# A change to a kernel

A Trainium2 kernel in raw Bass. Each change is traced through the code before it is run; then its result is given, and at the end why.

## The inputs

From the reference program:

~~~python
kernel_name = 'mk_seq_postln_d2_jaxref_r8_02b5e2'
~~~

The reference program's inputs, by name, type and shape:

~~~text
L0_attn_x: float32 [4, 256, 256]
L0_attn_wq: float32 [256, 256]
L0_attn_wk: float32 [256, 256]
L0_attn_wv: float32 [256, 256]
L0_attn_wo: float32 [256, 256]
L0_attn_fq1_w: float32 [16, 16]
L0_attn_fq1_b: float32 [16]
L0_attn_fq2_w: float32 [16, 16]
L0_attn_fq2_b: float32 [16]
L0_attn_fk1_w: float32 [16, 16]
L0_attn_fk1_b: float32 [16]
L0_attn_fk2_w: float32 [16, 16]
L0_attn_fk2_b: float32 [16]
L0_attn_norm_w: float32 [16]
L0_ffn_W_gate: float32 [16, 256]
L0_ffn_W_qkv: float32 [768, 256]
L1_attn_qkv_w: float32 [6144, 256]
L1_attn_out_w: float32 [256, 2048]
L1_attn_gate_w: float32 [2048, 256]
L1_attn_norm_w: float32 [2048]
L1_ffn_norm1_w: float32 [256]
L1_ffn_norm2_w: float32 [256]
L1_ffn_wq: float32 [256, 2048]
L1_ffn_wk: float32 [256, 512]
L1_ffn_wv: float32 [256, 512]
L1_ffn_wo: float32 [2048, 256]
L1_ffn_gate_w: float32 [256, 8]
L1_ffn_w1: float32 [8, 256, 512]
L1_ffn_w3: float32 [8, 256, 512]
L1_ffn_w2: float32 [8, 512, 256]
~~~

## The kernel

This version passes the check below. Parts that the changes do not touch are left out, as marked.

~~~python
from contextlib import ExitStack
import numpy as np
import concourse.bass as bass
from concourse import mybir
F32 = mybir.dt.float32
F32R = mybir.dt.float32r
BF16 = mybir.dt.bfloat16
ALU = mybir.AluOpType
ACT = mybir.ActivationFunctionType
X = mybir.AxisListType.X
P = 128
LEAD = 8
EPS = 1e-5
BATCH, SEQ, D = 4, 256, 256
TOK = BATCH * SEQ
NT = TOK // P
KD = D // P
TPB = SEQ // P
CAUSAL = 384
H0, HD0 = 16, 16
H1, HD1 = 32, 64
PAIRS = H1 // 2
HQ, HKV, HDQ = 16, 4, 128
GROUP = HQ // HKV
# ... lines 25 to 31 left out
class Core:
    def __init__(self, nc, dram, out, ctx):
        self.nc, self.dram, self.out, self.ctx = nc, dram, out, ctx
        self.ps = ctx.enter_context(nc.psum_tensor("ps", [P, 8, 512], F32))
# ... lines 36 to 52 left out
        self.xT = self.tile(ctx, "xT", [P, KD, TOK])
        self.xTh = self.tile(ctx, "xTh", [P, KD, TOK], F32R)
        self.xTl = self.tile(ctx, "xTl", [P, KD, TOK], F32R)
    def tile(self, ctx, name, shape, dt=F32):
        return ctx.enter_context(self.nc.sbuf_tensor(name, shape, dt))
    def sems(self, ctx, prefix, names):
        return [self.ctx.enter_context(self.nc.semaphore(f"{prefix}_{n}")) for n in names.split()]
# ... lines 60 to 64 left out
def need(eng, sem, value):
    if value > 0:
        eng.wait_ge(sem, value)
# ... lines 68 to 74 left out
def split_product(pe, out, wh, wl, xh, xl, ks):
    passes = [(wh, xl), (wl, xh), (wh, xh)]
    n = 0
    for k in ks:
        for w, x in passes:
            mm = pe.matmul(out, w(k), x(k), start=(n == 0), stop=(n == 3 * len(ks) - 1))
            n += 1
    return mm
# ... lines 83 to 85 left out
def layer0_linear_attention(c):
    nc, ps = c.nc, c.ps
# ... lines 88 to 90 left out
    with ExitStack() as ctx:
        def sb(name, shape, dt=F32):
            return c.tile(ctx, "a_" + name, shape, dt)
        w = sb("w", [P, 3, KD, D])
        wh = sb("wh", [P, 3, KD, D], F32R)
        wl = sb("wl", [P, 3, KD, D], F32R)
# ... lines 97 to 107 left out
        s_m = sb("s_m", [P, 8, CAUSAL])
# ... lines 109 to 120 left out
        zeroed, next_in, next_hi = c.sems(ctx, "a", "zeroed next_in next_hi")
# ... lines 122 to 146 left out
        def _(dve):
# ... lines 148 to 167 left out
            with dve.Fori(0, BATCH // SLOTS) as i:
# ... lines 169 to 204 left out
                def add(u):
# ... lines 206 to 381 left out
def normalise(c, tag, src, dst, rms=False, turned=None, weight=None, store=False, following=None, rms_too=None):
    nc, ps = c.nc, c.ps
    with ExitStack() as ctx:
        def sb(name, shape, dt=F32):
            return c.tile(ctx, f"{tag}_{name}", shape, dt)
# ... lines 387 to 417 left out
        def _(dve):
# ... lines 419 to 432 left out
            if rms_too is not None:
# ... lines 434 to 438 left out
                dve.tensor_scalar(rstd2[:], var[:], EPS, None, ALU.add).then_inc(var_ready, 1)
# ... lines 440 to 444 left out
                for t in range(NT):
                    dve.tensor_scalar(rms_too[:, t, :], src[:, t, :], mv[:, t, 0:1], var[:, t:t + 1], ALU.subtract, ALU.mult).then_inc(n_ready, 1)
            for t in range(NT if rms_too is None else 0):
                if rms:
                    dve.tensor_scalar(dst[:, t, :], src[:, t, :], rstd[:, t:t + 1], None, ALU.mult).then_inc(n_ready, 1)
                else:
                    dve.tensor_scalar(dst[:, t, :], src[:, t, :], mv[:, t, 0:1], rstd[:, t:t + 1], ALU.subtract, ALU.mult).then_inc(n_ready, 1)
            if turned in ("split", "both"):
                for n in range(4):
                    half, k = n // 2, n % 2
                    dve.wait_ge(hi_ready, so["hi_ready"] + n + 1)
                    cols = slice(half * 512, (half + 1) * 512)
                    if weight is None:
                        dve.tensor_tensor(c.xTl[:, k, cols], ps[:, n, :], c.xTh[:, k, cols].bitcast(F32), ALU.subtract).then_inc(lo_ready, 1)
                    else:
                        dve.scalar_tensor_tensor(c.xTl[:, k, cols], ps[:, n, :], wcol[:, k:k + 1], c.xTh[:, k, cols].bitcast(F32),
                                                 ALU.mult, ALU.subtract).then_inc(lo_ready, 1)
# ... lines 462 to 505 left out
def layer0_gated_attention(c, following):
    nc, ps = c.nc, c.ps
# ... lines 508 to 512 left out
    with ExitStack() as ctx:
        def sb(name, shape, dt=F32):
            return c.tile(ctx, "g_" + name, shape, dt)
        wh, wl = c.wh_gated, c.wl_gated
# ... lines 517 to 534 left out
        pool_sems = (padded,) = c.sems(ctx, "g", "padded")
        pe_sems = z_ps, lg_ps, kv_ps, q_ps, kT_ps, s_ps, t_ps, pv_ps, o_turned = c.sems(
            ctx, "g", "z_ps lg_ps kv_ps q_ps kT_ps s_ps t_ps pv_ps o_turned")
        dve_sems = z_ready, picked_ps, k_ready, copied, nm_ready, pT_ready, rs_ready, o_scaled, kT_copied, chain = c.sems(
            ctx, "g", "z_ready picked_ps k_ready copied nm_ready pT_ready rs_ready o_scaled kT_copied chain")
        act_sems = z_copied, e_ready, q_ready, kT_ready, p_ready, o_ready = c.sems(ctx, "g", "z_copied e_ready q_ready kT_ready p_ready o_ready")
# ... lines 541 to 556 left out
        def _(dve):
# ... lines 558 to 560 left out
            nmax, esum, emax, erec, top, first = (gstat[:, n] for n in range(6))
# ... lines 562 to 566 left out
            dve.tensor_tensor(z, logits, wide(nmax), ALU.add).then_inc(z_ready, 1)
# ... lines 568 to 573 left out
            link(dve.scalar_tensor_tensor(cand, eq, -16.0, c.iota.unsqueeze(1).broadcast_to((P, NT, H0)), ALU.mult, ALU.add))
            link(dve.tensor_reduce(first, cand, X, ALU.min))
            link(dve.tensor_tensor(one_hot, cand, wide(first), ALU.is_equal))
            link(dve.tensor_tensor(top_hot, one_hot, wide(top), ALU.mult))
            dve.wait_ge(padded, LEAD + 3)
            for t in range(NT):
                dve.wait_ge(kv_ps, LEAD + t + 1)
                kv = ps[:, 5 + t % 3, :].rearrange("p (a h d) -> p a h d", a=2, h=H0)
                dve.tensor_tensor(picked[:, 0], kv[:, 0], one_hot[:, t, :].unsqueeze(2).broadcast_to((P, H0, HD0)), ALU.mult)
                dve.tensor_tensor(picked[:, 1], kv[:, 1], top_hot[:, t, :].unsqueeze(2).broadcast_to((P, H0, HD0)), ALU.mult).then_inc(picked_ps, 1)
                dve.wait_ge(picked_ps, LEAD + t + 1)
                dve.tensor_reduce(v_pad[:, t, 0:HD0], picked[:, 1].rearrange("p h d -> p d h"), X, ALU.add)
                link(dve.tensor_reduce(k_tok[:, t, :], picked[:, 0].rearrange("p h d -> p d h"), X, ALU.add))
                for par in range(2):
                    dst = k_pad[:, t, par, :].rearrange("p (g r) -> p g r", g=4)[:, :, par * HD0:(par + 1) * HD0]
                    dve.tensor_copy(dst, k_tok[:, t, :].unsqueeze(1).broadcast_to((P, 4, HD0))).then_inc(k_ready, 1)
            dve.wait_ge(padded, LEAD + 4)
            for n in range(4):
                half, par = n // 2, n % 2
                dve.wait_ge(kT_ps, LEAD + n + 1)
                for g in range(2, 4) if half else ():
                    rows = slice(32 * g, 32 * g + 32)
                    dve.tensor_copy(k_rows[rows, 2 * g + par, half * 512:(half + 1) * 512], ps[rows, 1 + n, :]).then_inc(kT_copied, 1)
            with dve.Fori(0, BATCH // SLOTS) as i:
                dve.wait_ge(pv_ps, LEAD + QUADS * i)
                for u in range(SLOTS):
                    s = SLOTS * i + u
                    dve.tensor_scalar(q_T[:, u], q_all[:, :, bass.ds(s * SEQ, SEQ)], 1.0, None, ALU.mult)
                    dve.tensor_scalar(v_seq[:, u], v_pad[:, bass.ds(s * TPB, TPB), :], 1.0, None, ALU.mult).then_inc(copied, 1)
                for n in range(ITEMS + 9):
                    if n < ITEMS:
# ... lines 605 to 607 left out
                        dve.tensor_reduce(neg_max[:, n % 4, 1:2], ps[:, n % 3, P:CAUSAL], X, ALU.max, negate=True).then_inc(nm_ready, 1)
                    m = n - 3
                    if 0 <= m < ITEMS:
                        dve.wait_ge(t_ps, LEAD + ITEMS * i + m + 1)
                        dve.wait_ge(pv_ps, LEAD + QUADS * i + m // 4 - 1)
                        dve.tensor_copy(probsT[:, m % 8, :], ps[:, 3 + m % 2, 0:CAUSAL]).then_inc(pT_ready, 1)
                    for u in range(SLOTS):
                        for t, at in enumerate((22, 24)):
                            if n == H0 * u + at:
                                seq = TPB * (SLOTS * i + u) + t
# ... lines 618 to 621 left out
                                dve.tensor_tensor(o_tok[:, t], turned[:, :, 0:HD0], rsum[:, t, :].unsqueeze(2).broadcast_to((P, H0, HD0)), ALU.mult).then_inc(o_scaled, 1)
                                dve.wait_ge(o_scaled, LEAD + seq + 1)
                                tile = bass.ds(seq, 1)
                                dve.tensor_tensor(c.y[:, tile, :], o_tok[:, t].rearrange("p h d -> p (h d)").unsqueeze(1), c.x[:, tile, :], ALU.add)
        @block.scalar
        def _(act):
# ... lines 628 to 637 left out
            for n in range(4):
                half, par = n // 2, n % 2
                act.wait_ge(kT_ps, LEAD + n + 1)
                for g in range(2 if half else 4):
                    rows = slice(32 * g, 32 * g + 32)
                    act.activation(k_rows[rows, 2 * g + par, half * 512:(half + 1) * 512], ps[rows, 1 + n, :], ACT.Copy).then_inc(kT_ready, 1)
            with act.Fori(0, BATCH // SLOTS) as i:
                act.activation(table[:], c.iota[:, 0:1], ACT.Exp)
                for n in range(ITEMS + 5):
                    if n < ITEMS:
                        act.wait_ge(nm_ready, LEAD + ITEMS * i + n + 1)
                        act.wait_ge(t_ps, LEAD + ITEMS * i + n - 3)
                        for b, cols in enumerate((slice(0, P), slice(P, CAUSAL))):
                            ex = act.activation(probs[:, n % 4, cols], ps[:, n % 3, cols], ACT.Exp, bias=neg_max[:, n % 4, b:b + 1])
                        ex.then_inc(p_ready, 1)
                    for u in range(SLOTS):
                        for half, at in enumerate((12, 20)):
                            if n == H0 * u + at:
                                act.wait_ge(pv_ps, LEAD + QUADS * i + 4 * u + 2 * half + 2)
                                act.wait_ge(o_turned, LEAD + TPB * (SLOTS * i + u))
                                act.activation(o_sb[:, half, :], ps[:, 6 + half, :], ACT.Copy).then_inc(o_ready, 1)
        @block.tensor
        def _(pe):
            give_lead(pe, pe_sems)
            for n in range(2):
                half = slice(n * 512, (n + 1) * 512)
                split_product(pe, ps[0:H0, 5 + n, :], lambda k: wh[:, k, QKV:], lambda k: wl[:, k, QKV:],
                              lambda k: c.xTh[:, k, half], lambda k: c.xTl[:, k, half], range(KD)).then_inc(z_ps, 1)
            for n in range(4):
# ... lines 667 to 671 left out
                m, half = n // 2, slice(n % 2 * 512, (n % 2 + 1) * 512)
                split_product(pe, ps[:, 1 + n, :], lambda k: wh[:, k, m * P:(m + 1) * P], lambda k: wl[:, k, m * P:(m + 1) * P],
                              lambda k: c.xTh[:, k, half], lambda k: c.xTl[:, k, half], range(KD)).then_inc(q_ps, 1)
            for t in range(NT):
                tok = slice(t * P, (t + 1) * P)
                if t >= 3:
                    pe.wait_ge(picked_ps, LEAD + t - 2)
                split_product(pe, ps[:, 5 + t % 3, :], lambda k: c.xTh[:, k, tok], lambda k: c.xTl[:, k, tok],
                              lambda k: wh[:, k, D:QKV], lambda k: wl[:, k, D:QKV], range(KD)).then_inc(kv_ps, 1)
# ... lines 681 to 694 left out
            with pe.Fori(0, BATCH // SLOTS) as i:
                def scores(n):
# ... lines 697 to 702 left out
                    pe.matmul(bank[:, 0:CAUSAL], c.ident16[:], c.neg16[:], start=True, stop=False)
                    pe.matmul(bank[:, 0:P], q_T[:, u, m, 0:P], rows[:, bass.ds((SLOTS * i + u) * SEQ, P)], start=False, stop=False)
                    pe.matmul(bank[:, P:CAUSAL], q_T[:, u, m, P:SEQ], rows[:, bass.ds((SLOTS * i + u) * SEQ, SEQ)], start=False, stop=True).then_inc(s_ps, 1)
# ... lines 706 to 711 left out
                def values(quad):
# ... lines 713 to 719 left out
                    for q in range(4):
                        mm = pe.matmul(out[PAD * q:PAD * (q + 1), P:SEQ], v_seq[:, u, 1, :], probsT[:, (4 * quad + q) % 8, SEQ:CAUSAL],
                                       start=False, stop=True)
                    mm.then_inc(pv_ps, 1)
                def turn_outputs(u, t):
                    pe.wait_ge(o_ready, LEAD + 2 * (SLOTS * i + u) + 2)
                    pe.wait_ge(o_scaled, LEAD + TPB * (SLOTS * i + u) + t)
# ... lines 727 to 738 left out
                        if n - H0 * u in (21, 23):
                            turn_outputs(u, (n - H0 * u - 21) // 2)
class DecayWeights:
    PROJ = KD * 4 * P
    def __init__(self, c, ctx):
        def sb(name, shape, dt=F32):
            return c.tile(ctx, "d_" + name, shape, dt)
        self.c = c
# ... lines 747 to 770 stand in the diff
        qk = self.projections(self.stage[:, 0:self.PROJ], slice(0, 2 * P))
        wh, wl = self.wh[:, :, 0:2 * P], self.wl[:, :, 0:2 * P]
        pool.wait_ge(self.qk_in, 16 * (n + 1))
# ... lines 774 to 788 stand in the diff
        pool.tensor_tensor(self.wo[:], wo, norm_w, ALU.mult).then_inc(self.o_scaled, 1)
        pool.wait_ge(self.o_scaled, n + 1)
        pool.tensor_tensor(self.wo_hi[:], self.wo[:], self.nought[:].broadcast_to((P, D)), ALU.add).then_inc(self.o_high, 1)
        pool.wait_ge(self.o_high, n + 1)
# ... lines 793 to 805 stand in the diff
    HALF = TOK // 2
    STEPS = 2 * PAIRS
# ... lines 808 to 820 stand in the diff
        sq_sum = sb("sq_sum", [P, TOK])
        gated = sb("gated", [P, HALF])
        gated_hi = sb("gated_hi", [P, HALF], F32R)
        gated_lo = sb("gated_lo", [P, HALF], F32R)
        ones = sb("ones", [P, 1])
        stat = sb("stat", [P, 3, NT])
        first_keys = k_T[:].rearrange("p (b n) -> p b n", b=2)[:, :, 0:P]
        (decay_in,) = c.sems(ctx, "d", "decay_in")
        qk_ps, v_ps, g_ps, s_ps, pv_ps, op_ps, ss_ps = c.sems(ctx, "d", "qk_ps v_ps g_ps s_ps pv_ps op_ps ss_ps")
        sm_ready, og_ready, out_lo, qk_lo, var_ready, rs_ready = c.sems(ctx, "d", "sm_ready og_ready out_lo qk_lo var_ready rs_ready")
        qk_out, v_out, g_out, out_hi, qk_hi, sq_ready, acc_out, sd_ready = c.sems(ctx, "d", "qk_out v_out g_out out_hi qk_hi sq_ready acc_out sd_ready")
        sq_added, zeros = c.sems(ctx, "d", "sq_added zeros")
        block = ctx.enter_context(nc.Block())
        GATE_OF, VALUES_OF = 7, 6
        @block.sync
# ... lines 836 to 843 stand in the diff
                    sp.dma_start(decay[:], c.dram["decay"][(s + 1) % PAIRS]).then_inc(decay_in, 16)
# ... lines 845 to 854 stand in the diff
            pool.memset(sq_sum[:], 0.0).then_inc(zeros, 1)
            pool.wait_ge(zeros, 2)
            pool.wait_ge(qk_ps, 2)
            pre.split_qk(pool, 1)
# ... lines 859 to 871 stand in the diff
        @block.vector
        def _(dve):
            def low_queries(s):
                dve.wait_ge(qk_hi, 2 * s + 1)
                dve.tensor_tensor(q_lo, q_T[:], q_hi.bitcast(F32), ALU.subtract).then_inc(qk_lo, 1)
            def low_keys(s):
                dve.wait_ge(qk_hi, 2 * s + 2)
                dve.tensor_tensor(k_lo, first_keys, k_hi.bitcast(F32), ALU.subtract).then_inc(qk_lo, 1)
            def mask(s, b):
                dve.wait_ge(s_ps, 2 * s + b + 1)
                if b == 0:
                    dve.wait_ge(decay_in, 16 * (s + 1))
                    need(dve, pv_ps, s)
                dve.tensor_tensor(s_m[:, 2 * b:2 * b + 2, :], ps[:, 2 + 2 * b:4 + 2 * b, 0:CAUSAL], decay[:], ALU.mult).then_inc(sm_ready, 1)
            def gate_out(s):
                dve.wait_ge(pv_ps, s + 1)
                dve.wait_ge(g_out, s + 1)
                need(dve, out_hi, s)
                dve.scalar_tensor_tensor(gated[:], gate[:], 1.0, ps[:, VALUES_OF, :], ALU.add, ALU.mult).then_inc(og_ready, 1)
            def low_out(s):
                dve.wait_ge(out_hi, s + 1)
                need(dve, op_ps, s)
                dve.tensor_tensor(gated_lo[:], gated[:], gated_hi[:].bitcast(F32), ALU.subtract).then_inc(out_lo, 1)
            def variance(half):
                cols = slice(4 * half, 4 * half + 4)
                dve.wait_ge(ss_ps, half + 1)
                dve.tensor_scalar(stat[:, 0, cols], ps[:, 3, 0:4], 1.0 / (H1 * HD1), EPS, ALU.mult, ALU.add).then_inc(var_ready, 1)
            def scale(half):
                cols = slice(4 * half, 4 * half + 4)
                dve.wait_ge(sd_ready, half + 1)
                dve.reciprocal(stat[:, 2, cols], stat[:, 1, cols]).then_inc(rs_ready, 1)
                dve.wait_ge(rs_ready, 2 * half + 1)
                dve.tensor_scalar(stat[:, 0, cols], stat[:, 2, cols], 0.5, None, ALU.mult).then_inc(rs_ready, 1)
                dve.wait_ge(rs_ready, 2 * half + 2)
            following.split(dve)
            low_queries(0)
            low_keys(0)
            for s in range(STEPS):
# ... lines 910 to 922 stand in the diff
                        dve.scalar_tensor_tensor(c.y[:, t, :], c.y[:, t, :], stat[:, 0, t:t + 1], c.x[:, t, :], ALU.mult, ALU.add)
            variance(1)
            scale(1)
            dve.wait_ge(op_ps, STEPS)
            for t in range(4, NT):
                dve.scalar_tensor_tensor(c.y[:, t, :], ps[:, t // 2 % 2, t % 2 * D:(t % 2 + 1) * D], stat[:, 0, t:t + 1], c.x[:, t, :], ALU.mult, ALU.add)
        @block.scalar
        def _(act):
            def queries(s):
                act.wait_ge(qk_ps, 2 * s + 1)
                act.activation(q_T[:], ps[:, 2, :], ACT.Silu).then_inc(qk_out, 1)
                act.wait_ge(qk_out, 2 * s + 1)
                act.activation(q_hi, q_T[:], ACT.Copy).then_inc(qk_hi, 1)
            def keys(s):
                act.wait_ge(qk_ps, 2 * s + 2)
                act.activation(k_T[:], ps[:, 4, :], ACT.Silu).then_inc(qk_out, 1)
                act.wait_ge(qk_out, 2 * s + 2)
                act.activation(k_hi, first_keys, ACT.Copy).then_inc(qk_hi, 1)
            def root(half):
# ... lines 942 to 956 stand in the diff
                need(act, op_ps, s)
                act.activation(gated_hi[:], gated[:], ACT.Copy).then_inc(out_hi, 1)
# ... lines 959 to 967 stand in the diff
        def _(pe):
            def tokens(s):
                half = s // PAIRS
                return slice(half * HALF, (half + 1) * HALF)
            def clear():
                for bank in range(2):
                    pe.matmul(ps[:, bank, :], c.warm16[:, 0:P], c.warm16[:], start=True, stop=False, skip_group_check=True)
            def project_in(s, cols, bank):
                return split_product(pe, ps[:, bank, :], lambda k: wh[:, k, cols], lambda k: wl[:, k, cols],
                                     lambda k: c.xTh[:, k, tokens(s)], lambda k: c.xTl[:, k, tokens(s)], range(KD))
            def queries_keys(s):
# ... lines 979 to 1000 stand in the diff
                    for n, (k, q) in enumerate(((k_hi, q_lo), (k_lo, q_hi), (k_hi, q_hi))):
                        for bank, rows in heads:
                            pe.matmul(bank[:, 0:SEQ], k[rows, b, :], q[rows, queries], start=(n == 0), stop=(n == 2))
                    for bank, rows in heads:
# ... lines 1005 to 1018 stand in the diff
                for o, ws, ready in ((gated_hi, (pre.wo_lo, pre.wo_hi), out_hi), (gated_lo, (pre.wo_hi,), out_lo)):
                    pe.wait_ge(ready, s + 1)
                    for t in range(4):
                        for w in ws:
                            mm = pe.matmul(ps[:, t // 2, t % 2 * D:(t % 2 + 1) * D], o[:, t * P:(t + 1) * P], w[:], start=False, stop=False, skip_group_check=True)
                mm.then_inc(op_ps, 1)
            def squares(half):
                pe.wait_ge(sq_added, PAIRS * (half + 1))
                pe.wait_ge(zeros, 2)
                for t in range(4):
                    mm = pe.matmul(ps[:, 3, t:t + 1], sq_sum[:, (4 * half + t) * P:(4 * half + t + 1) * P], ones[:], start=True, stop=True)
# ... lines 1030 to 1044 stand in the diff
                project_out(s)
            squares(1)
class GroupedWeights:
    def __init__(self, c, ctx):
        def sb(name, shape, dt=F32):
            return c.tile(ctx, "e_" + name, shape, dt)
        self.stage = sb("stage", [P, 1 + GROUP, KD, P])
        self.wh = sb("wh", [P, 1 + GROUP, KD, P], F32R)
        self.wl = sb("wl", [P, 1 + GROUP, KD, P], F32R)
        self.wv = sb("wv", [P, KD, HKV * P])
        self.wvh = sb("wvh", [P, KD, HKV * P], F32R)
        self.wvl = sb("wvl", [P, KD, HKV * P], F32R)
        self.rope = sb("rope", [P, 4, 512])
        self.loaded, self.tables_in, self.hi = c.sems(ctx, "e", "loaded tables_in hi")
        self.c = c
    def load(self, sp):
        dram = self.c.dram
        for tile, source in ((self.stage, dram["w_grouped"][0]), (self.wv, dram["wv_grouped"])):
            sp.dma_start(tile[:], source).then_inc(self.loaded, 16)
        sp.dma_start(self.rope[:], dram["rope"]).then_inc(self.tables_in, 16)
    def prepare(self, pool):
        pass
    def split(self, eng):
        eng.wait_ge(self.loaded, 32)
        eng.tensor_copy(self.wh[:], self.stage[:]).then_inc(self.hi, 1)
        eng.tensor_copy(self.wvh[:], self.wv[:]).then_inc(self.hi, 1)
        eng.wait_ge(self.hi, 2)
        eng.tensor_tensor(self.wl[:], self.stage[:], self.wh[:].bitcast(F32), ALU.subtract)
        eng.tensor_tensor(self.wvl[:], self.wv[:], self.wvh[:].bitcast(F32), ALU.subtract)
def layer1_grouped_attention(c, pre, spent):
    nc, ps = c.nc, c.ps
    PIECES = 1 + GROUP
    with ExitStack() as ctx:
        def sb(name, shape, dt=F32):
            return c.tile(ctx, "e_" + name, shape, dt)
        stage, wh, wl, rope = pre.stage, pre.wh, pre.wl, pre.rope
# ... lines 1081 to 1084 left out
        k_T = spent.stage[:, 0:TOK]
# ... lines 1086 to 1092 left out
        probs = sb("probs", [P, 4, CAUSAL])
        probsT = sb("probsT", [P, 2, CAUSAL])
# ... lines 1095 to 1097 left out
        stage_in, wo_in = c.sems(ctx, "e", "stage_in wo_in")
        pe_sems = proj_ps, v_ps, s_ps, t_ps, pv_ps, wo_ps = c.sems(ctx, "e", "proj_ps v_ps s_ps t_ps pv_ps wo_ps")
        dve_sems = w_hi, w_split, turned_ps, nm_ready, rs_ready, v_copied, pT_ready, wo_high, wo_split, o_low = c.sems(
            ctx, "e", "w_hi w_split turned_ps nm_ready rs_ready v_copied pT_ready wo_high wo_split o_low")
        act_sems = v_ready, p_ready, o_high = c.sems(ctx, "e", "v_ready p_ready o_high")
        pool_sems = roped, pn_ready = c.sems(ctx, "e", "roped pn_ready")
# ... lines 1104 to 1113 left out
        first = [("k", 1), ("k", 0), ("q", 2 * GROUP), ("q", 2 * GROUP + 1)]
# ... lines 1115 to 1118 left out
        def projected(g, key):
            return LEAD + len(first) + len(order) * g + order.index(key) + 1
# ... lines 1121 to 1127 left out
        def half_of(key):
            return slice(key[1] % 2 * 512, (key[1] % 2 + 1) * 512)
        @block.sync
        def _(sp):
            sp.dma_start(wo[:], c.dram["wo_grouped"][0]).then_inc(wo_in, 16)
            with sp.Fori(0, HKV) as g:
                sp.wait_ge(w_split, LEAD + PIECES * g)
                sp.dma_start(stage[:].rearrange("p a k n -> p (a k) n"),
                             c.dram["w_grouped"][bass.ds(g + 1, 1)].rearrange("b p a k n -> p (b a k) n")).then_inc(stage_in, 16)
                sp.wait_ge(wo_split, LEAD + GROUP * (g + 1))
                sp.dma_start(wo[:], c.dram["wo_grouped"][bass.ds(g + 1, 1)].rearrange("b p h d -> p (b h) d")).then_inc(wo_in, 16)
        @block.gpsimd
        def _(pool):
            give_lead(pool, pool_sems)
            def rotate(key, count, slot):
                pool.wait_ge(turned_ps, count)
                dst = k_T[:, half_of(key)] if key[0] == "k" else q_T[:, key[1] // 2 % 2, half_of(key)]
                pool.tensor_tensor(dst, by_cos[:, slot, :], by_sin[:, slot, :], ALU.add).then_inc(roped, 1)
            for n, key in enumerate(first):
                rotate(key, LEAD + n + 1, n % 2)
            with pool.Fori(0, HKV) as g:
                for t in range(ITEMS + 2):
                    if 1 <= t <= ITEMS:
                        u = t - 1
                        pool.wait_ge(rs_ready, LEAD + ITEMS * g + u + 1)
                        pool.tensor_tensor(probs[:, u % 4, 0:P], probs[:, u % 4, 0:P], rsum[:, u % 4, 0:1].broadcast_to((P, P)), ALU.mult).then_inc(pn_ready, 1)
                        pool.tensor_tensor(probs[:, u % 4, P:CAUSAL], probs[:, u % 4, P:CAUSAL], rsum[:, u % 4, 1:2].broadcast_to((P, SEQ)), ALU.mult).then_inc(pn_ready, 1)
# ... lines 1155 to 1160 left out
        def _(dve):
# ... lines 1162 to 1169 left out
            dve.wait_ge(pre.tables_in, 16)
            def split_out(head, n):
                dve.tensor_copy(wo_hi[:, head], wo[:, head]).then_inc(wo_high, 1)
                dve.wait_ge(wo_high, LEAD + n)
                dve.tensor_tensor(wo_lo[:, head], wo[:, head], wo_hi[:, head].bitcast(F32), ALU.subtract).then_inc(wo_split, 1)
            for n, key in enumerate(first):
# ... lines 1176 to 1180 left out
            with dve.Fori(0, HKV) as g:
                for t in range(ITEMS + 3):
                    if t < ITEMS:
# ... lines 1184 to 1187 left out
                        dve.tensor_reduce(neg_max[:, t % 4, 1:2], bank[:, P:CAUSAL], X, ALU.max, negate=True).then_inc(nm_ready, 1)
# ... lines 1189 to 1199 left out
                    if 2 <= t < ITEMS + 2 and t not in project_at:
# ... lines 1201 to 1203 left out
                        dve.tensor_copy(probsT[:, u % 2, :], ps[:, 6, 0:CAUSAL]).then_inc(pT_ready, 1)
                    if t >= 3:
                        u = t - 3
                        dve.wait_ge(o_high, LEAD + ITEMS * g + u + 1)
                        dve.wait_ge(wo_ps, LEAD + ITEMS * g + u - 1)
                        dve.tensor_tensor(o_lo[:, u % 2, :], ps[:, 7, 0:SEQ], o_hi[:, u % 2, :].bitcast(F32), ALU.subtract).then_inc(o_low, 1)
# ... lines 1210 to 1215 left out
                    if t in split_at:
                        piece = split_at[t]
                        dve.wait_ge(stage_in, 16 * g + 16)
                        dve.tensor_copy(wh[:, piece], stage[:, piece]).then_inc(w_hi, 1)
                        dve.wait_ge(w_hi, LEAD + PIECES * g + piece + 1)
                        dve.tensor_tensor(wl[:, piece], stage[:, piece], wh[:, piece].bitcast(F32), ALU.subtract).then_inc(w_split, 1)
# ... lines 1222 to 1226 left out
        def _(act):
            give_lead(act, act_sems)
            for t in range(NT):
                act.wait_ge(v_ps, LEAD + t + 1)
                act.activation(v_all[:, t, :], ps[:, 6 + t % 2, :], ACT.Copy).then_inc(v_ready, 1)
            with act.Fori(0, HKV) as g:
                act.activation(table[:], c.iota[:, 0:1], ACT.Exp)
                for t in range(ITEMS + 3):
# ... lines 1235 to 1241 left out
                    if t >= 2 and t in project_at:
# ... lines 1243 to 1245 left out
                        act.activation(probsT[:, u % 2, :], ps[:, 6, 0:CAUSAL], ACT.Copy).then_inc(pT_ready, 1)
                    if t >= 3:
# ... lines 1248 to 1250 left out
                        act.activation(o_hi[:, u % 2, :], ps[:, 7, 0:SEQ], ACT.Copy).then_inc(o_high, 1)
        @block.tensor
        def _(pe):
            give_lead(pe, pe_sems)
            def project(key):
                piece = 0 if key[0] == "k" else 1 + key[1] // 2 % GROUP
                half = half_of(key)
                split_product(pe, ps[:, 4 + at[key] % 2, :], lambda k: wh[:, piece, k, :], lambda k: wl[:, piece, k, :],
                              lambda k: c.xTh[:, k, half], lambda k: c.xTl[:, k, half], range(KD)).then_inc(proj_ps, 1)
            def project_v(t):
# ... lines 1261 to 1263 left out
                split_product(pe, ps[:, 6 + t % 2, :], lambda k: c.xTh[:, k, tok], lambda k: c.xTl[:, k, tok],
                              lambda k: pre.wvh[:, k, :], lambda k: pre.wvl[:, k, :], range(KD)).then_inc(v_ps, 1)
# ... lines 1266 to 1280 left out
            with pe.Fori(0, HKV) as g:
                for t in range(ITEMS + 4):
                    if t < ITEMS:
                        b = t % 4
                        if b == 0:
                            pe.wait_ge(roped, LEAD + len(first) + len(order) * g + 2 * (t // 4))
# ... lines 1287 to 1291 left out
                        pe.matmul(bank[:, P:CAUSAL], q[:, P:SEQ], keys, start=False, stop=True).then_inc(s_ps, 1)
# ... lines 1293 to 1315 left out
                    if 3 <= t < ITEMS + 3:
# ... lines 1317 to 1323 left out
                        pe.matmul(out[:, P:SEQ], v[:, TPB * b + 1, :], s[:, SEQ:CAUSAL], start=False, stop=True).then_inc(pv_ps, 1)
# ... lines 1325 to 1327 left out
class RoutedExperts:
    W1, W3, W2, WC = 0, KD * FF, 2 * KD * FF, 3 * KD * FF
    def __init__(self, c, ctx):
        def sb(name, shape, dt=F32):
            return c.tile(ctx, "f_" + name, shape, dt)
# ... lines 1333 to 1341 left out
        self.loaded, self.norm_in, self.rows_zeroed, self.hi, self.made = c.sems(ctx, "f", "loaded norm_in rows_zeroed hi made")
    def load(self, sp):
        sp.dma_start(self.wg[:], self.c.dram["w_router"]).then_inc(self.loaded, 16)
        sp.dma_start(self.wcol[:], self.c.dram["norm2"]).then_inc(self.norm_in, 16)
        zeros = self.c.warm16[:].bitcast(F32).unsqueeze(1).broadcast_to((P, SLOTS // P, D))
        sp.dma_start(self.rows.rearrange("(n p) d -> p n d", p=P), zeros).then_inc(self.rows_zeroed, 16)
    def prepare(self, pool):
# ... lines 1349 to 1351 left out
        pool.tensor_tensor(self.wgl[:], self.wg[:], self.wgh[:].bitcast(F32), ALU.subtract).then_inc(self.made, 1)
        pool.memset(self.ones16[:], 1.0).then_inc(self.made, 1)
        pool.tensor_tensor(self.before16[:], self.c.tri[:, 0:P], self.c.ident, ALU.subtract).then_inc(self.made, 1)
def layer1_experts(c, pre):
    nc, ps = c.nc, c.ps
    W1, W3, W2, WC = pre.W1, pre.W3, pre.W2, pre.WC
    FT = FF // P
    PARTS = (slice(W1, W3), slice(W3, W2), slice(W2, WC))
    GATHERS = 4
    with ExitStack() as ctx:
        def sb(name, shape, dt=F32):
            return c.tile(ctx, "f_" + name, shape, dt)
# ... lines 1364 to 1369 left out
        earlier = sb("earlier", [P, EXPERTS + 1, EXPERTS])
# ... lines 1371 to 1381 left out
        stage = [sb(f"stage{n}", [P, WC]) for n in range(2)]
        wh = [sb(f"wh{n}", [P, WC], F32R) for n in range(2)]
        wl = [sb(f"wl{n}", [P, WC], F32R) for n in range(2)]
# ... lines 1385 to 1445 left out
        def _(dve):
# ... lines 1447 to 1449 left out
            m1, m2, first, diff, ex, den, p1, p2 = (gs[:, n] for n in range(8))
# ... lines 1451 to 1492 left out
            def weight_low(j, part):
                dve.wait_ge(w_high, 3 * j + part + 1)
                cols = PARTS[part]
# ... lines 1496 to 1712 left out
def kernel(**inputs):
# ... lines 1714 to 1736 left out
    wq, wk, wv = (a[f"L1_ffn_{n}"] for n in ("wq", "wk", "wv"))
# ... lines 1738 to 1754 left out
    dram = {}
    for name in arrays:
        arrays[name] = np.ascontiguousarray(arrays[name])
        dram[name] = nc.dram_tensor("in_" + name, arrays[name].shape, mybir.dt.from_np(arrays[name].dtype), kind="ExternalInput").ap()
# ... lines 1759 to 1762 left out
~~~

## The check

Each version is built for the chip and then run in the instruction-level simulator with its race detector on. The run must end, and the outputs must be finite and agree with the reference within bounds. A version can fail by a data race, a semaphore race, a deadlock, NaN or inf, wrong values, a read of memory that it has not written, or a refusal by the build. The simulator fills memory that was never written with NaN and refuses most reads of bytes that still belong to an earlier tile. The race detector takes semaphore waits and drains, with what follows from them, as order. Queue order serves between TensorE's matmuls and transposes, except in the row-tile case below; on another engine it does not order a compute instruction's write after an earlier compute instruction's read, whatever the distance. It also counts as data races, when nothing orders them, two engines on one PSUM bank and 32-partition quadrant, reads included; two matmuls from different row tiles of one tiling mode into one bank and quadrant; and two Pool instructions in which different Q7 cores both read or both write the same 16 partitions, the cores being counted from each operand's start partition. A wait on an engine's compute instruction covers its earlier compute instructions. Most reads of SBUF or PSUM bytes last written under another tensor's name are refused, padding included.

## Change 1, to the kernel above

~~~diff
--- before.py
+++ after.py
@@ -747,24 +747,30 @@
         self.stage = sb("stage", [P, self.PROJ + D + 1])
         self.wh = sb("wh", [P, KD, 3 * P], F32R)
         self.wl = sb("wl", [P, KD, 3 * P], F32R)
-        self.wv = sb("wv", [P, KD, P])
+        self.stage_v = sb("stage_v", [P, KD, 2, P])
+        self.wvh = sb("wvh", [P, KD, 2, P], F32R)
+        self.wvl = sb("wvl", [P, KD, 2, P], F32R)
         self.wo = sb("wo", [P, D])
         self.wo_hi = sb("wo_hi", [P, D], F32R)
         self.wo_lo = sb("wo_lo", [P, D], F32R)
         self.nought = sb("nought", [P, 1])
-        self.qk_in, self.gv_in, self.o_in, self.zeroed = c.sems(ctx, "d", "qk_in gv_in o_in zeroed")
-        self.qk_high, self.qk_split, self.g_high, self.gv_split, self.o_scaled, self.o_high, self.o_split = c.sems(
-            ctx, "d", "qk_high qk_split g_high gv_split o_scaled o_high o_split")
+        self.qk_in, self.g_in, self.v_in, self.o_in, self.zeroed = c.sems(ctx, "d", "qk_in g_in v_in o_in zeroed")
+        self.qk_high, self.qk_split, self.g_high, self.g_split, self.v_high, self.v_split, self.o_scaled, self.o_high, self.o_split = c.sems(
+            ctx, "d", "qk_high qk_split g_high g_split v_high v_split o_scaled o_high o_split")
     def projections(self, tile, cols):
         return tile.rearrange("p (k n) -> p k n", k=KD)[:, :, cols]
     def load_qk(self, sp, n):
         cols = slice(0, 2 * P)
         source = self.projections(self.c.dram["w_decay"][n % PAIRS][:, 0:self.PROJ], cols)
         sp.dma_start(self.projections(self.stage[:, 0:self.PROJ], cols), source).then_inc(self.qk_in, 16)
-    def load_gv(self, sp, n):
-        cols = slice(2 * P, 4 * P)
+    def load_g(self, sp, n):
+        cols = slice(2 * P, 3 * P)
         source = self.projections(self.c.dram["w_decay"][n % PAIRS][:, 0:self.PROJ], cols)
-        sp.dma_start(self.projections(self.stage[:, 0:self.PROJ], cols), source).then_inc(self.gv_in, 16)
+        sp.dma_start(self.projections(self.stage[:, 0:self.PROJ], cols), source).then_inc(self.g_in, 16)
+    def load_v(self, sp, n):
+        for j in range(2):
+            source = self.projections(self.c.dram["w_decay"][(2 * n + j) % PAIRS][:, 0:self.PROJ], slice(3 * P, 4 * P))
+            sp.dma_start(self.stage_v[:, :, j, :], source).then_inc(self.v_in, 16)
     def load_o(self, sp, n):
         sp.dma_start(self.stage[:, self.PROJ:], self.c.dram["w_decay"][n % PAIRS][:, self.PROJ:]).then_inc(self.o_in, 16)
     def split_qk(self, pool, n):
@@ -774,15 +780,19 @@
         pool.tensor_tensor(wh, qk, self.nought[:].unsqueeze(1).broadcast_to((P, KD, 2 * P)), ALU.add).then_inc(self.qk_high, 1)
         pool.wait_ge(self.qk_high, n + 1)
         pool.tensor_tensor(wl, qk, wh.bitcast(F32), ALU.subtract).then_inc(self.qk_split, 1)
-    def split_gv(self, pool, n):
-        gv = self.projections(self.stage[:, 0:self.PROJ], slice(2 * P, 4 * P))
-        nought = self.nought[:].unsqueeze(1).broadcast_to((P, KD, P))
+    def split_g(self, pool, n):
+        g = self.projections(self.stage[:, 0:self.PROJ], slice(2 * P, 3 * P))
         wh, wl = self.wh[:, :, 2 * P:], self.wl[:, :, 2 * P:]
-        pool.wait_ge(self.gv_in, 16 * (n + 1))
-        pool.tensor_tensor(wh, gv[:, :, 0:P], nought, ALU.add).then_inc(self.g_high, 1)
-        pool.tensor_tensor(self.wv[:], gv[:, :, P:], nought, ALU.add)
+        pool.wait_ge(self.g_in, 16 * (n + 1))
+        pool.tensor_tensor(wh, g, self.nought[:].unsqueeze(1).broadcast_to((P, KD, P)), ALU.add).then_inc(self.g_high, 1)
         pool.wait_ge(self.g_high, n + 1)
-        pool.tensor_tensor(wl, gv[:, :, 0:P], wh.bitcast(F32), ALU.subtract).then_inc(self.gv_split, 1)
+        pool.tensor_tensor(wl, g, wh.bitcast(F32), ALU.subtract).then_inc(self.g_split, 1)
+    def split_v(self, pool, n):
+        stage, wh, wl = (t[:].rearrange("p k j n -> p (k j n)") for t in (self.stage_v, self.wvh, self.wvl))
+        pool.wait_ge(self.v_in, 32 * (n + 1))
+        pool.tensor_tensor(wh, stage, self.nought[:].broadcast_to((P, KD * 2 * P)), ALU.add).then_inc(self.v_high, 1)
+        pool.wait_ge(self.v_high, n + 1)
+        pool.tensor_tensor(wl, stage, wh.bitcast(F32), ALU.subtract).then_inc(self.v_split, 1)
     def split_o(self, pool, n):
         wo, norm_w = self.stage[:, self.PROJ:self.PROJ + D], self.stage[:, self.PROJ + D:].broadcast_to((P, D))
         pool.wait_ge(self.o_in, 16 * (n + 1))
@@ -793,13 +803,15 @@
         pool.tensor_tensor(self.wo_lo[:], self.wo[:], self.wo_hi[:].bitcast(F32), ALU.subtract).then_inc(self.o_split, 1)
     def load(self, sp):
         self.load_qk(sp, 0)
-        self.load_gv(sp, 0)
+        self.load_v(sp, 0)
+        self.load_g(sp, 0)
         self.load_o(sp, 0)
     def prepare(self, pool):
         pool.memset(self.nought[:], 0.0).then_inc(self.zeroed, 1)
         pool.wait_ge(self.zeroed, 1)
         self.split_qk(pool, 0)
-        self.split_gv(pool, 0)
+        self.split_v(pool, 0)
+        self.split_g(pool, 0)
         self.split_o(pool, 0)
 def layer1_decay_attention(c, pre, following):
     nc, ps = c.nc, c.ps
@@ -808,13 +820,13 @@
     with ExitStack() as ctx:
         def sb(name, shape, dt=F32):
             return c.tile(ctx, "d_" + name, shape, dt)
-        wh, wl, wv = pre.wh, pre.wl, pre.wv
+        wh, wl, wvh, wvl = pre.wh, pre.wl, pre.wvh, pre.wvl
         q_hi, q_lo = (w[:].rearrange("p k n -> p (k n)")[:, 0:HALF] for w in (c.wh_gated, c.wl_gated))
         k_hi, k_lo = (w[:].rearrange("p k n -> p (k n)")[:, HALF:HALF + 2 * P].rearrange("p (b n) -> p b n", b=2) for w in (c.wh_gated, c.wl_gated))
         decay = sb("decay", [P, 2, CAUSAL])
         q_T = sb("q_T", [P, HALF])
         k_T = sb("k_T", [P, HALF])
-        v = sb("v", [P, 4, P])
+        v = sb("v", [P, 4, 2, P])
         gate = sb("gate", [P, HALF])
         s_m = sb("s_m", [P, 4, CAUSAL])
         sq = sb("sq", [P, HALF])
@@ -836,8 +848,9 @@
         def _(sp):
             sp.dma_start(decay[:], c.dram["decay"][0]).then_inc(decay_in, 16)
             pre.load_qk(sp, 1)
-            pre.load_gv(sp, 1)
+            pre.load_g(sp, 1)
             pre.load_o(sp, 1)
+            pre.load_v(sp, 1)
             for s in range(STEPS):
                 if s + 1 < STEPS:
                     sp.wait_ge(sm_ready, 2 * s + 2)
@@ -845,10 +858,13 @@
                 if s + 2 < STEPS:
                     sp.wait_ge(pre.qk_split, s + 2)
                     pre.load_qk(sp, s + 2)
-                    sp.wait_ge(pre.gv_split, s + 2)
-                    pre.load_gv(sp, s + 2)
+                    sp.wait_ge(pre.g_split, s + 2)
+                    pre.load_g(sp, s + 2)
                     sp.wait_ge(pre.o_split, s + 2)
                     pre.load_o(sp, s + 2)
+                if s % 2 == 1 and s + 3 < STEPS:
+                    sp.wait_ge(pre.v_split, s // 2 + 2)
+                    pre.load_v(sp, s // 2 + 2)
         @block.gpsimd
         def _(pool):
             pool.memset(ones[:], 1.0).then_inc(zeros, 1)
@@ -859,13 +875,16 @@
             for s in range(STEPS):
                 if s + 1 < STEPS:
                     pool.wait_ge(g_ps, s + 1)
-                    pre.split_gv(pool, s + 1)
+                    pre.split_g(pool, s + 1)
                 if s + 2 < STEPS:
                     pool.wait_ge(qk_ps, 2 * s + 4)
                     pre.split_qk(pool, s + 2)
                 if s + 1 < STEPS:
                     pool.wait_ge(op_ps, s + 1)
                     pre.split_o(pool, s + 1)
+                if s % 2 == 0 and s + 2 < STEPS:
+                    pool.wait_ge(v_ps, s + 2)
+                    pre.split_v(pool, s // 2 + 1)
                 cols = slice(s // PAIRS * HALF, (s // PAIRS + 1) * HALF)
                 pool.wait_ge(sq_ready, s + 1)
                 pool.tensor_tensor(sq_sum[:, cols], sq_sum[:, cols], sq[:], ALU.add).then_inc(sq_added, 1)
@@ -910,13 +929,13 @@
                 mask(s, 0)
                 mask(s, 1)
                 gate_out(s)
-                if s == PAIRS + 1:
+                if s == PAIRS + 2:
                     variance(0)
                 low_out(s)
                 if s + 1 < STEPS:
                     low_queries(s + 1)
                     low_keys(s + 1)
-                if s == PAIRS + 1:
+                if s == PAIRS + 2:
                     scale(0)
                     dve.wait_ge(acc_out, 2)
                     for t in range(4):
@@ -942,15 +961,18 @@
                 cols = slice(4 * half, 4 * half + 4)
                 act.wait_ge(var_ready, half + 1)
                 act.activation(stat[:, 1, cols], stat[:, 0, cols], ACT.Sqrt).then_inc(sd_ready, 1)
+            def values_of(n):
+                for b in range(2):
+                    act.wait_ge(v_ps, 2 * n + b + 1)
+                    act.activation(v[:, 2 * b:2 * b + 2].rearrange("p t j d -> p (t j d)"), ps[:, 3 + 2 * b, :], ACT.Silu).then_inc(v_out, 1)
             queries(0)
             keys(0)
+            values_of(0)
             for s in range(STEPS):
                 if s == PAIRS:
                     act.wait_ge(op_ps, PAIRS)
                     for bank in range(2):
                         act.activation(c.y[:, 2 * bank:2 * bank + 2, :].rearrange("p t d -> p (t d)"), ps[:, bank, :], ACT.Copy).then_inc(acc_out, 1)
-                act.wait_ge(v_ps, s + 1)
-                act.activation(v[:].rearrange("p t d -> p (t d)"), ps[:, VALUES_OF, :], ACT.Silu).then_inc(v_out, 1)
                 act.wait_ge(g_ps, s + 1)
                 act.activation(gate[:], ps[:, GATE_OF, :], ACT.Tanh, scale=0.5).then_inc(g_out, 1)
                 act.wait_ge(og_ready, s + 1)
@@ -959,9 +981,11 @@
                 if s + 1 < STEPS:
                     queries(s + 1)
                     keys(s + 1)
+                    if s % 2 == 1:
+                        values_of(s // 2 + 1)
                 need(act, sq_added, s)
                 act.activation(sq[:], ps[:, VALUES_OF, :], ACT.Square).then_inc(sq_ready, 1)
-                if s == PAIRS + 1:
+                if s == PAIRS + 2:
                     root(0)
             root(1)
         @block.tensor
@@ -979,22 +1003,24 @@
                 pe.wait_ge(pre.qk_split, s + 1)
                 project_in(s, slice(0, P), 2).then_inc(qk_ps, 1)
                 project_in(s, slice(P, 2 * P), 4).then_inc(qk_ps, 1)
-            def values_in(s):
-                pe.wait_ge(pre.gv_split, s + 1)
-                need(pe, sq_ready, s)
-                first = tokens(s).start
-                for t in range(4):
-                    for k in range(KD):
-                        mm = pe.matmul(ps[:, VALUES_OF, t * P:(t + 1) * P], c.xT[:, k, first + t * P:first + (t + 1) * P], wv[:, k, :],
-                                       start=(k == 0), stop=(k == KD - 1))
-                mm.then_inc(v_ps, 1)
+            def values_in(n):
+                pe.wait_ge(pre.v_split, n + 1)
+                first = tokens(2 * n).start
+                for b in range(2):
+                    for t in (2 * b, 2 * b + 1):
+                        cols = slice(first + t * P, first + (t + 1) * P)
+                        mm = split_product(pe, ps[:, 3 + 2 * b, t % 2 * D:(t % 2 + 1) * D], lambda k: c.xTh[:, k, cols], lambda k: c.xTl[:, k, cols],
+                                           lambda k: wvh[:, k].rearrange("p j n -> p (j n)"), lambda k: wvl[:, k].rearrange("p j n -> p (j n)"), range(KD))
+                    mm.then_inc(v_ps, 1)
             def gates_in(s):
+                pe.wait_ge(pre.g_split, s + 1)
                 need(pe, g_out, s)
                 project_in(s, slice(2 * P, 3 * P), GATE_OF).then_inc(g_ps, 1)
             def scores(s):
-                if s == PAIRS + 2:
+                if s == PAIRS + 3:
                     pe.wait_ge(var_ready, 1)
                 pe.wait_ge(qk_lo, 2 * s + 2)
+                pe.wait_ge(v_out, 2 * (s // 2) + 2)
                 for b in range(2):
                     heads = [(ps[:, 2 + 2 * b + h, :], slice(h * HD1, (h + 1) * HD1)) for h in range(2)]
                     queries, late = slice(b * SEQ, (b + 1) * SEQ), slice(b * SEQ + P, (b + 1) * SEQ)
@@ -1005,14 +1031,14 @@
                         mm = pe.matmul(bank[:, SEQ:CAUSAL], k_T[rows, late], q_T[rows, late], start=True, stop=True)
                     mm.then_inc(s_ps, 1)
             def values(s):
-                pe.wait_ge(v_out, s + 1)
+                need(pe, sq_ready, s)
                 for b in range(2):
                     pe.wait_ge(sm_ready, 2 * s + b + 1)
                     outs = [ps[r:r + HD1, VALUES_OF, b * SEQ:(b + 1) * SEQ] for r in (0, HD1)]
                     for n, out in enumerate(outs):
-                        pe.matmul(out, v[:, TPB * b, n * HD1:(n + 1) * HD1], s_m[:, 2 * b + n, 0:SEQ], start=True, stop=False)
+                        pe.matmul(out, v[:, TPB * b, s % 2, n * HD1:(n + 1) * HD1], s_m[:, 2 * b + n, 0:SEQ], start=True, stop=False)
                     for n, out in enumerate(outs):
-                        mm = pe.matmul(out[:, P:SEQ], v[:, TPB * b + 1, n * HD1:(n + 1) * HD1], s_m[:, 2 * b + n, SEQ:CAUSAL], start=False, stop=True)
+                        mm = pe.matmul(out[:, P:SEQ], v[:, TPB * b + 1, s % 2, n * HD1:(n + 1) * HD1], s_m[:, 2 * b + n, SEQ:CAUSAL], start=False, stop=True)
                 mm.then_inc(pv_ps, 1)
             def project_out(s):
                 pe.wait_ge(pre.o_split, s + 1)
@@ -1030,15 +1056,17 @@
                 mm.then_inc(ss_ps, 1)
             clear()
             queries_keys(0)
+            values_in(0)
             for s in range(STEPS):
                 scores(s)
-                values_in(s)
                 gates_in(s)
                 values(s)
-                if s == PAIRS + 1:
+                if s == PAIRS + 2:
                     squares(0)
                 if s + 1 < STEPS:
                     queries_keys(s + 1)
+                    if s % 2 == 1:
+                        values_in(s // 2 + 1)
                 if s == PAIRS:
                     pe.wait_ge(acc_out, 2)
                     clear()
~~~

### Trace

**Step 1. The hunks in order.**
- DecayWeights.\_\_init\_\_: `wv` [P,2,128] goes; `stage_v`, `wvh`, `wvl` [P,2,2,128] come. Semaphores: gv_in, gv_split become g_in, v_in, g_split, v_split, plus v_high.
- load_gv becomes load_g (cols 256:384) and load_v (two DMAs, pairs 2n and 2n+1).
- split_gv becomes split_g and split_v on Pool.
- load and prepare: v between qk and g.
- decay layer: `v` becomes [P,4,2,P].
- sync: load_v(1) up front, later load_v(s//2+2) on odd s.
- gpsimd: split_v(s//2+1) on even s.
- vector: variance(0) and scale(0) move from PAIRS+1 to PAIRS+2.
- scalar: values_of(n) reads banks 3 and 5; root(0) moves.
- tensor: values_in(n) writes banks 3 and 5; gates_in waits g_split; scores waits v_out; values waits sq_ready; squares(0) moves.

**Step 2. Space and counts.** Growth per partition is 3·2048 − 1024 + 2048 = 7168 bytes. Three semaphores are added. Neither total can be formed, because many allocations are left out. Lines 1081 to 1092 might name `spent.wv`; only `spent.stage`, whose shape is unchanged, is visible.

**Step 3. Shapes and sources.** PROJ is 2·4·128 = 1024, so `projections` gives [128,2,512], and slice 384:512 gives [128,2,128], the shape of `stage_v[:, :, j, :]`. For n=0 the pairs are 0,1; for n=8 they are 0,1 again through `% PAIRS`, where step 16 begins the second half; for n=15 they are 14,15. `tokens(2 * n)` has the same half as 2n+1, since PAIRS=16 is even. In split_v each flattened operand is 512 wide, and nought is broadcast to 512. Pool touches SBUF only, every operand starting at partition 0. Both F32R tensors are written by Pool arithmetic before PE reads them, as wo_hi is.

**Step 4. Layout of v.** For t in 0..3 the output is `ps[:, 3 + 2 * b, t % 2 * D:...]`, 256 fp32 columns ordered (j, d). The two t of a bank fill 512 columns, one 2 KiB bank. The second group's start clears the first group's bits, but that group has stopped. PSUM data survives such a clear, as the Trainium skill's PSUM page says, so the completed t=0 sums stand. ACT copies 512 columns into `v[:, 2 * b:2 * b + 2]` as (t j d), so values(s) reading `v[:, TPB * b, s % 2, ...]` and `TPB * b + 1` gets tokens 2b and 2b+1 of pair s. The lambdas capture `cols` but are called inside the same trip. The product has three hi/lo passes over both k, using the xTh and xTl that project_in already reads.

**Step 5. Do banks 3 and 5 collide?** Users are scores (2+2b+h), mask, squares (3), variance (3), values_in and values_of.
- s=0: queries_keys(0) writes 2 and 4, values_in(0) writes 3 and 5. ACT reads 2, 4, then 3 after v_ps≥1 and 5 after v_ps≥2. PE reaches scores(0) only past `pe.wait_ge(v_out, 2 * (s // 2) + 2)` = 2, after both reads.
- s=1: values(1) has waited sm_ready 3 and 4, so both mask reads are complete before values_in(1). scores(2) waits v_out 4, and scores(3) also 4, already met.
- s=18: squares(0) writes bank 3 after sm_ready 38. No values_in follows, as 18 is even. scores(19) matches `if s == PAIRS + 3` and waits var_ready 1. values_in(10), at s=19, comes later still. Under the old s=17 position values_in(9) would have followed at once; the move closes that.
- Last: values_in(15) is at s=29; squares(1) follows mask(31), already waited on in values(31).

**Step 6. Bank 6 and v.** The old values_in held the sq_ready wait; now `need(pe, sq_ready, s)` heads values(s), before its first write to bank 6. The DVE read by gate_out(s−1) is covered: og_ready s precedes ACT's out_hi s, which project_out(s−1) waited for. Square(s) follows ACT's og_ready s+1 wait, so the two readers do not overlap. Could ACT overwrite v while values(2n−1) reads it? PE issues that before values_in(n), and values_of(n) waits that call's v_ps; this covers the earlier matmuls.

**Step 7. Pool weights.** Pool at even s waits `v_ps, s + 2`: s=0 wants 2, s=18 wants 20 (values_in(9) ends at 20), s=28 wants 30. PE's values_in waited v_split n+1, so the new wvh write is also ordered after Pool's own previous wvh read. wvl is covered likewise. In split_v the read of wvh follows v_high n+1.
For g, Pool waits g_ps s+1, and `gates_in` has waited g_split s+1, so removing the gv_split wait leaves no gap. g_high is waited on inside split_g.

**Step 8. DMA counts.** load_v(0) brings v_in to 32 and load_v(1) to 64; each wait takes the full total, so partial completions of the two DMAs cannot satisfy it. The DMA page of the Trainium skill warns about intermediate values; every later pair is issued only after v_split shows the previous one consumed. sync s=1 waits v_split 2 and loads n=2; s=27 waits 15 and loads n=15; s=29 loads nothing. Pool consumes n=1..15 at s=0..28, the last at v_in 512. load_v(1) overwrites what prepare read; does anything separate them? `block = ctx.enter_context(nc.Block())` opens the decay layer's own block, but the caller of prepare is left out, so this rests on an unseen boundary.

**Step 9. Is there a cycle?** PE at s=2n−1 waits v_split n+1. Pool supplies it in trip 2n−2 after g_ps 2n−1, qk_ps 4n, op_ps 2n−1 and v_ps 2n, all issued by PE by the end of trip 2n−2. Its DMA was issued in sync trip 2n−3, needing only g and o splits of 2n−2 (Pool trip 2n−3) and v_split n (Pool trip 2n−4).
values(s) wants sq_ready s. ACT does Square(s−1) after queries, keys and perhaps values_of, all fed before PE's scores(s); its sq_added s−1 comes from Pool trip s−2. That trip's v_ps s was given by values_in(s/2−1).
At s=18 DVE's variance(0) gets ss_ps from PE after values(18); low_out and low_keys(19) precede scale(0). ACT's root(0) follows Square(18), needing sq_added 18 from Pool trip 17. PE then waits in values(19) for mask(19), which follows scale(0). No loop closes.

**Step 10. Moved statistics.** squares(0) needs sq_added 16, supplied by Pool trip 15. The c.y update still waits acc_out 2. The stat columns of the two halves stay apart.

**Step 11. Weighing.** No printed line yields a fault. The riskiest new access is values_in writing banks 3 and 5 among scores, masks and squares; it is closed by `pe.wait_ge(v_out, 2 * (s // 2) + 2)`, the sm_ready waits in values, and the move to PAIRS+2. The remaining doubts are unseen space and semaphore totals, an unseen use of `spent.wv` and the unseen boundary before `load_v(1)`. The forecast is a pass.

Verdict before the run: it passes the check (chance of passing: 85 in 100).

### Result

The version passed the check. It also gave the right result on a Trainium2 chip.

## Why change 1 passed

A near version failed with a data race:

~~~text
PsumBankConflict: PSUM bank conflict (core 0): PE WRITE(ps) and the earlier DVE READ(ps) both use PSUM bank 3, partitions 0-31, and nothing orders them: the earlier instruction is DVE instruction #579 and engine PE is only synchronized with DVE instructions through #577.
Prior Instruction I-4345 : DVE TensorScalarPtr wait:S[d_ss_ps]>=1 out=[dt.float32@d_stat_set:[[24, 128], [1, 4]]] in=[dt.float32@ps_set+1536:[[4096, 128], [1, 4]], 0.00048828125, 0.00001] op0=AluOpType.mult reverse0=False op1=AluOpType.add reverse1=False apply_transpose=False is_tensor_scalar_addr=False is_scalar_tensor_tensor=False is_tensor_tensor_scan=False negate_second_output=False  update:S[d_var_ready]++1
[cut]
~~~

From that version to this one:

~~~diff
--- before.py
+++ after.py
@@ -930,5 +930,5 @@
                 mask(s, 1)
                 gate_out(s)
-                if s == PAIRS + 1:
+                if s == PAIRS + 2:
                     variance(0)
                 low_out(s)
@@ -936,5 +936,5 @@
                     low_queries(s + 1)
                     low_keys(s + 1)
-                if s == PAIRS + 1:
+                if s == PAIRS + 2:
                     scale(0)
                     dve.wait_ge(acc_out, 2)
@@ -986,5 +986,5 @@
                 need(act, sq_added, s)
                 act.activation(sq[:], ps[:, VALUES_OF, :], ACT.Square).then_inc(sq_ready, 1)
-                if s == PAIRS + 1:
+                if s == PAIRS + 2:
                     root(0)
             root(1)
@@ -1018,5 +1018,5 @@
                 project_in(s, slice(2 * P, 3 * P), GATE_OF).then_inc(g_ps, 1)
             def scores(s):
-                if s == PAIRS + 2:
+                if s == PAIRS + 3:
                     pe.wait_ge(var_ready, 1)
                 pe.wait_ge(qk_lo, 2 * s + 2)
@@ -1062,5 +1062,5 @@
                 gates_in(s)
                 values(s)
-                if s == PAIRS + 1:
+                if s == PAIRS + 2:
                     squares(0)
                 if s + 1 < STEPS:
~~~

The riskiest place is PSUM bank 3, which gained a writer: `values_in` writes banks 3 and 5 at the end of odd trips. `squares(0)` writes bank 3, and `variance(0)` on DVE reads it back.

In the near version `squares(0)` ran at s = 17. In the same trip `queries_keys(18)` (banks 2 and 4) and then `values_in(9)` (bank 3) followed. The wait written for the DVE read, `pe.wait_ge(var_ready, 1)`, stood in `scores(18)`, after `values_in(9)`. The `out_lo` wait in `project_out(17)` also covers that read, but it too comes after `values_in(9)`.

The message names the reader. DVE #579 waits `S[d_ss_ps]>=1`, reads four columns at `ps_set+1536` (bank 3) and increments `d_var_ready`, so it is `variance(0)`. PE is ordered only through #577, likely the second mask of s = 17, which `values(17)` waits for. The PE writer is cut from the message. By elimination it is `values_in(9)`: between `squares(0)` and the next wait that covers the read, no other PE call writes bank 3.

Now `squares(0)` runs at s = 18. That trip is even, so `if s % 2 == 1:` admits no `values_in`. The next PE write to bank 3 is in `scores(19)`, behind `if s == PAIRS + 3:` and the `var_ready` wait.

The deciding rule is the check's: two engines on one bank and quadrant must be ordered. The PSUM page gives the same hazard on trn2.

The trace in hindsight. The forecast was right. Step 5 decided it: it placed `squares(0)` at the even s = 18, found the `var_ready` wait in `scores(19)`, and named the s = 17 danger that the near run shows.

Step 5 says `values_in(9)` "would have followed at once"; `queries_keys(18)` comes between, on banks 2 and 4.

Step 9 says the load in sync trip 2n−3 was issued "needing only g and o splits of 2n−2" and v_split n. That trip also waits sm_ready 4n−4 and qk_split 2n−1; both come from work before PE's `values_in(n)`, so no cycle appears.

Steps 2 and 8 rested on left-out lines: the space and semaphore totals, a use of `spent.wv`, and the boundary before `load_v(1)`. The pass settles these for the check, and the chip gave the right result.

To carry over. When a change gives a PSUM bank a new TensorE writer in alternate trips, list every other engine's read of that bank, one-off statistics included, and check that the wait for each read stands before the next write in that trip's parity.
